# A change to a kernel

A Trainium2 kernel in Tile for eight cores. Each change is traced through the code before it is run; then its result is given, and at the end why.

## The inputs

From the reference program:

~~~python
kernel_name = 'mk_xattn_ffn_d1_seqx_r8_fab4b9'
~~~

The reference program's inputs, by name, type and shape, before any split over the cores:

~~~text
x: bfloat16 [32, 64, 512]
ctx_4096: bfloat16 [32, 64, 512]
L0_ffn_gate_w: bfloat16 [16, 512]
L0_ffn_w_gate_up: bfloat16 [16, 256, 512]
L0_ffn_w_down: bfloat16 [16, 512, 128]
L0_ffn_shared_w_gate_up: bfloat16 [1024, 512]
L0_ffn_shared_w_down: bfloat16 [512, 512]
~~~

## The kernel

This version passes the check below.

~~~python
import ml_dtypes
import numpy as np
from concourse import mybir
from concourse.libnrt import PhysicalAddress, get_dma_mask_from_physical, logical_to_physical_core_id
F32 = mybir.dt.float32
F32R = mybir.dt.float32r
BF = mybir.dt.bfloat16
ACT = mybir.ActivationFunctionType
ALU = mybir.AluOpType
AX = mybir.AxisListType
def input_shard_spec():
    return {
        "x": (("core_a", "core_b", "hbm"), None, None),
        "ctx_4096": (("core_a", "core_b", "hbm"), None, None),
    }
def _round_r(a):
    u = np.ascontiguousarray(a, np.float32).view(np.uint32).astype(np.uint64)
    u = (u + 0x7FF + ((u >> 12) & 1)) & 0xFFFFF000
    return u.astype(np.uint32).view(np.float32)
def _dft(n):
    t = np.arange(n)
    re = [np.cos(2 * np.pi * f * t / n) for f in range(n // 2 + 1)]
    im = [-np.sin(2 * np.pi * f * t / n) for f in range(n // 2 + 1)]
    fwd = np.array(re + im[1 : n // 2])
    swp = np.array(im + re[1 : n // 2])
    s = np.full(n // 2 + 1, 2.0)
    s[0] = s[-1] = 1.0
    c = np.array([s[f] * re[f] / n for f in range(n // 2 + 1)])
    sn = np.array([-s[f] * im[f] / n for f in range(n // 2 + 1)])
    m1 = np.concatenate([c, c[1 : n // 2]])
    m2 = np.concatenate([sn, -sn[1 : n // 2]])
    return fwd, swp, m1, m2
def _consts():
    fwd, swp, m1, m2 = _dft(64)
    two = lambda a: np.kron(np.eye(2), a)
    fq, fs = two(fwd.T), two(swp.T)
    i1, i2 = two(m1), two(m2)
    fw, sw, n1, n2 = _dft(128)
    wf = np.concatenate([fw.T[:64], fw.T[:64]])
    ext = np.zeros((64, 128))
    ext[np.arange(64), np.arange(64)] = 1
    ext[63, 64:] = 1
    vb, vc = ext @ fw.T, ext @ sw.T
    vb, vc = np.concatenate([vb, vb]), np.concatenate([vc, vc])
    z = np.zeros((128, 64))
    g1 = np.concatenate([z, n1[:, :64], z], 1)
    g2 = np.concatenate([z, -n2[:, :64], z], 1)
    first = np.concatenate([fq, fs, i1, i2], 1)
    rest = np.concatenate([vb, vc, wf, g1, g2, np.eye(128)], 1)
    return _round_r(first), _round_r(rest)
class Bank:
    def __init__(self):
        self.users, self.slot, self.busy = 0, None, {}
class Step:
    def __init__(self, eng, dur, fn, deps, banks, prio):
        self.eng, self.dur, self.fn, self.deps, self.banks, self.prio = eng, dur, fn, deps, banks, prio
        self.end = None
class Plan:
    def __init__(self, nbanks):
        self.steps, self.made, self.free = [], {}, [0.0] * nbanks
    def at(self, key, t):
        s = Step("DMA", 0, None, [], [], 0)
        s.end = t
        self.made.setdefault(key, []).append(s)
    def add(self, eng, dur, prio, fn, r="", w="", banks=()):
        deps = [s for k in r.split() for s in self.made[k]]
        s = Step(eng, dur, fn, deps, list(banks), prio)
        s.slack = 2 * prio if prio < 100 else 500 if eng == "PE" else 200 if prio < 300 else 350
        if eng == "PE" and 400 <= prio < 1000:
            s.prio, s.slack = prio - 440, 300
        for b in s.banks:
            b.users += 1
        for k in w.split():
            self.made.setdefault(k, []).append(s)
        self.steps.append(s)
    def order(self, t0):
        free = dict.fromkeys(("PE", "ACT", "DVE", "POOL", "WIRE"), t0)
        todo, out = list(self.steps), []
        while todo:
            best = None
            for s in todo:
                if any(d.end is None for d in s.deps):
                    continue
                t = free[s.eng]
                for d in s.deps:
                    lag = (0 if s.eng == "PE" else 50) if d.eng == s.eng else 215 if d.eng == "PE" else (
                        260 if s.eng == "PE" else 140)
                    if s.eng == "PE" and 60 <= s.prio < 100 and t > 24000:
                        lag += 300
                    t = max(t, d.end + lag)
                for b in s.banks:
                    for e, d in b.busy.items():
                        if e != s.eng:
                            t = max(t, d + (220 if e == "PE" else 110))
                need = sum(b.slot is None for b in s.banks)
                if need:
                    m = sorted(self.free)[need - 1]
                    if m == float("inf"):
                        continue
                    t = max(t, m)
                k = (t + s.slack, s.prio)
                if best is None or k < best[0]:
                    best = (k, s)
            s = best[1]
            t = best[0][0] - s.slack
            for b in s.banks:
                if b.slot is None:
                    b.slot = min(range(len(self.free)), key=lambda i: self.free[i])
                    self.free[b.slot] = float("inf")
                b.users -= 1
            s.end = free[s.eng] = t + s.dur * (1.6 if s.eng == "PE" and t < 13600 else 1)
            for b in s.banks:
                b.busy[s.eng] = s.end
                if b.users == 0:
                    self.free[b.slot] = s.end + 110
            todo.remove(s)
            out.append((t, s))
        return out
def kernel(tc, ins, outs):
    nc = tc.nc
    out = outs[0]
    x, ctx = ins["x"], ins["ctx_4096"]
    c1, c2 = _consts()
    c1d = nc.inline_tensor(c1, name="dft_first")
    c2d = nc.inline_tensor(c2, name="dft_rest")
    sel = np.zeros((16, 16, 128), ml_dtypes.bfloat16)
    sel[np.arange(16), np.arange(16)] = 1.0
    seld = nc.inline_tensor(sel.reshape(16, 2048), name="expert_sel")
    with tc.sbuf_pool(name="const", bufs=1) as cp, tc.sbuf_pool(name="work", bufs=1) as wp, \
            tc.psum_pool(name="psum", bufs=1) as pp:
        xt = cp.tile([128, 2, 512], BF, name="xt")
        ct = cp.tile([128, 2, 512], BF, name="ct")
        k1 = cp.tile([128, 512], F32R, name="k1")
        k2 = cp.tile([128, 128 * 3 + 192 * 2 + 128], F32R, name="k2")
        xv = x.rearrange("(p b) s d -> (b s) p d", p=2)
        cv = ctx.rearrange("(p b) s d -> (b s) p d", p=2)
        selt = cp.tile([16, 16, 128], BF, name="selt")
        fz = cp.tile([128, 256], BF, name="fz")
        nc.vector.memset(fz[:], 0.0)
        warm = cp.tile([128, 1], F32, name="warm")
        with tc.manual_schedule(engines={mybir.EngineType.Activation, mybir.EngineType.SP}):
            nc.sync.dma_start(out=xt[:, 0], in_=xv[:, 0])
            nc.scalar.dma_start(out=ct[:, 0], in_=cv[:, 0])
            nc.sync.dma_start(out=k1[:, 0:256].bitcast(F32), in_=c1d[:, 0:256])
            nc.scalar.activation(warm[:], fz[:, 0:1], ACT.Exp)
            nc.scalar.dma_start(out=k1[:, 256:512].bitcast(F32), in_=c1d[:, 256:512])
            nc.scalar.dma_start(out=ct[:, 1], in_=cv[:, 1])
            nc.sync.dma_start(out=xt[:, 1], in_=xv[:, 1])
            nc.sync.dma_start(out=k2[:].bitcast(F32), in_=c2d[:, :])
            nc.scalar.dma_start(out=selt[:], in_=seld[:, :].rearrange("e (f p) -> e f p", f=16))
        fq, fs, i1, i2 = (k1[:, j * 128 : (j + 1) * 128] for j in range(4))
        vb, vc, wf = (k2[:, j * 128 : (j + 1) * 128] for j in range(3))
        g1, g2 = k2[:, 384:576], k2[:, 576:768]
        identr = k2[:, 768:896]
        gwt_b = cp.tile([128, 4, 16], BF, name="gwt_b")
        wg = cp.tile([128, 4, 4096], BF, name="wg")
        wd = cp.tile([128, 1, 8192], BF, name="wd")
        sg = cp.tile([128, 4, 1024], BF, name="sg")
        sd = cp.tile([128, 4, 512], BF, name="sd")
        gu, dn = ins["L0_ffn_w_gate_up"], ins["L0_ffn_w_down"]
        nc.sync.dma_start_transpose(gwt_b[:], ins["L0_ffn_gate_w"][:, :])
        nc.sync.dma_start_transpose(sg[:], ins["L0_ffn_shared_w_gate_up"][:, :])
        nc.sync.dma_start_transpose(sd[:], ins["L0_ffn_shared_w_down"][:, :])
        for j in range(4):
            nc.sync.dma_start_transpose(
                wg[:, :, j * 1024 : (j + 1) * 1024], gu[4 * j : 4 * j + 4].rearrange("e i h -> (e i) h"))
            nc.sync.dma_start_transpose(
                wd[:, :, j * 2048 : (j + 1) * 2048], dn[4 * j : 4 * j + 4].rearrange("e h i -> (e h) i"))
        cts = nc.dram_tensor("combine_rows", [16, 128], BF)
        plan = Plan(6)
        for key, t in (("x0", 11050), ("c0", 11650), ("k1", 11900), ("k1b", 12300), ("c1", 12950), ("x1", 13300), ("k2", 14400),
                       ("selt", 15000), ("gwb", 15500), ("sg", 17700), ("sd", 19800), ("wg0", 23600), ("wd0", 25400),
                       ("wg1", 29200), ("wd1", 31200), ("wg2", 35200), ("wd2", 37200), ("wg3", 41200), ("wd3", 43200)):
            plan.at(key, t)
        bank = [pp.tile([128, 512], F32, name=f"bank{i}") for i in range(6)]
        x1 = [pp.tile([128, 512], F32, name=f"x1_{p}") for p in range(2)]
        add = plan.add
        V, A, G, T = nc.vector, nc.scalar, nc.gpsimd, nc.tensor
        vec = lambda n, fast=False: 70 + n * (0.53 if fast else 1.04)
        act = lambda n: 70 + n * 0.84
        mmr = lambda n: 45 + n * 0.52
        mhalf = cp.tile([128, 1], F32, name="mhalf")
        G.memset(mhalf[:], -0.5)
        identb = cp.tile([128, 128], BF, name="identb")
        gwt = cp.tile([128, 4, 16], F32R, name="gwt")
        add("POOL", 230, 60, lambda: G.tensor_copy(identb[:], identr.bitcast(F32)), "k2", "identb")
        add("POOL", 180, 200, lambda: G.tensor_copy(gwt[:], gwt_b[:]), "gwb", "gwt")
        def new(name, shape, dt=F32):
            return wp.tile(shape, dt, name=name)
        def stats(p, n, src, r, pr):
            st, mv, rs = new(f"st{p}{n}", [128, 6]), new(f"mv{p}{n}", [128, 2]), new(f"rs{p}{n}", [128, 1])
            add("DVE", 602, pr, lambda: V.bn_stats(st[:], src), r, f"st{p}{n}")
            add("DVE", 75, pr, lambda: V.bn_aggr(mv[:], st[:]), f"st{p}{n}", f"mv{p}{n}")
            add("DVE", 70, pr, lambda: V.tensor_scalar(out=rs[:], in0=mv[:, 1:2], scalar1=1e-5, scalar2=None, op0=ALU.add),
                f"mv{p}{n}", f"ve{p}{n}")
            add("POOL", 505, pr, lambda: G.tensor_tensor(out=rs[:], in0=rs[:], in1=mhalf[:], op=ALU.pow),
                f"ve{p}{n}", f"rs{p}{n}")
            return mv, rs
        def attend(p):
            pr = 10 if p == 0 else 500
            ctr = new(f"ctr{p}", [128, 512], F32R)
            if p == 0:
                add("ACT", 520, pr, lambda: A.copy(ctr[:], ct[:, p]), f"c{p}", f"ctr{p}")
            else:
                add("DVE", 330, pr, lambda: V.tensor_copy(ctr[:], ct[:, p]), f"c{p}", f"ctr{p}")
            mv, rs = stats(p, 0, xt[:, p], f"x{p}", pr)
            q, fr = new(f"q{p}", [128, 512], F32R), new(f"fr{p}", [128, 128], F32R)
            add("DVE", 400, pr, lambda: V.tensor_scalar(out=q[:], in0=xt[:, p], scalar1=mv[:, 0:1], scalar2=None,
                                                        op0=ALU.subtract), f"mv{p}0", f"q{p}")
            add("DVE", 200, pr, lambda: V.tensor_scalar(out=fr[:], in0=fq.bitcast(F32), scalar1=rs[:], scalar2=None,
                                                        op0=ALU.mult), f"rs{p}0 k1", f"fr{p}")
            pv = new(f"pv{p}", [128, 2, 2, 2, 256], F32R)
            kbc = pv[:, 1].rearrange("c a b n -> c a (b n)").bitcast(F32)
            prd = pv[:, 0].rearrange("c a b n -> c a (b n)")
            for h in range(2):
                sl = slice(256 * h, 256 * h + 256)
                kb, qb = Bank(), Bank()
                def keys(kb=kb, sl=sl):
                    for i, f in enumerate((fq, fs)):
                        T.matmul(bank[kb.slot][:, 256 * i : 256 * i + 256], f, ctr[:, sl], start=True, stop=True)
                add("PE", 2 * mmr(256), pr + 1, keys, f"ctr{p} k1", f"kp{p}{h}", [kb])
                add("PE", mmr(256), pr, lambda qb=qb, sl=sl: T.matmul(
                    bank[qb.slot][:, 0:256], fr[:], q[:, sl], start=True, stop=True), f"q{p} fr{p}", f"qa{p}{h}", [qb])
                add("ACT", act(512), pr, lambda h=h, kb=kb: A.copy(kbc[:, h], bank[kb.slot][:]), f"kp{p}{h}", f"kbc{p}{h}", [kb])
                add("DVE", 602, pr, lambda sl=sl, h=h, qb=qb: V.tensor_tensor(
                    out=prd[:, :, sl], in0=bank[qb.slot][:, 0:256].unsqueeze(1).to_broadcast([128, 2, 256]),
                    in1=kbc[:, h].rearrange("c (i n) -> c i n", i=2), op=ALU.mult),
                    f"qa{p}{h} kbc{p}{h}", f"pr{p}{h}", [qb])
            m8, d8, nm = new(f"m8{p}", [128, 8, 8]), new(f"d8{p}", [128, 8, 8]), new(f"nm{p}", [128, 8])
            ee, mk, z = new(f"ee{p}", [128, 8, 64]), new(f"mk{p}", [128, 8, 64]), new(f"z{p}", [128, 8])
            w, wt = new(f"w{p}", [128, 8, 64], F32R), new(f"wt{p}", [128, 512], F32R)
            vbc = new(f"vbc{p}", [128, 2, 2, 512])
            cb_ = [Bank(), Bank()]
            co = lambda h: bank[cb_[h].slot][:, 0:256].rearrange("c (g t) -> c g t", g=4)
            for h in range(2):
                for c in range(2):
                    def corr(h=h, c=c):
                        o, cb = bank[cb_[h].slot][:, 128 * c : 128 * c + 128], 2 * h + c
                        T.matmul(o, prd[:, 0, cb * 128 : cb * 128 + 128], i1, start=True, stop=False)
                        T.matmul(o, prd[:, 1, cb * 128 : cb * 128 + 128], i2, start=False, stop=True)
                    add("PE", 2 * mmr(128), pr, corr, f"pr{p}{h} k1b", f"co{p}{h}", [cb_[h]])
            for h in range(2):
                g4 = slice(4 * h, 4 * h + 4)
                def top(h=h):
                    for g in range(4):
                        V.max(out=m8[:, 4 * h + g], in_=co(h)[:, g])
                add("DVE", 524, pr, top, f"co{p}{h}", f"m8{p}{h}", [cb_[h]])
                add("DVE", 75, pr - 40, lambda g4=g4: V.tensor_scalar(
                    out=nm[:, g4], in0=m8[:, g4, 0], scalar1=-1.0, scalar2=None, op0=ALU.mult), f"m8{p}{h}", f"nm{p}{h}")
                for u in range(2):
                    def expo(h=h, u=u):
                        for g in (2 * u, 2 * u + 1):
                            A.activation(ee[:, 4 * h + g], co(h)[:, g], ACT.Exp, bias=nm[:, 4 * h + g : 4 * h + g + 1])
                    add("ACT", 397, pr + h, expo, f"nm{p}{h} co{p}{h}", f"ee{p}{h}", [cb_[h]])
            add("DVE", 135, pr - 40, lambda: V.tensor_tensor(
                out=d8[:], in0=m8[:], in1=nm[:].unsqueeze(2).to_broadcast([128, 8, 8]), op=ALU.add), f"nm{p}0 nm{p}1", f"d8{p}")
            add("ACT", 150, pr - 40, lambda: A.activation(d8[:], d8[:], ACT.Exp), f"d8{p}", f"e8{p}")
            def norm():
                V.reduce_sum(z[:], d8[:], axis=AX.X)
                V.reciprocal(z[:], z[:])
            add("DVE", 270, pr + 1, norm, f"e8{p}", f"z{p}")
            for h in range(2):
                g4 = slice(4 * h, 4 * h + 4)
                add("DVE", 335, pr + 3 - 3 * h, lambda g4=g4, h=h: V.tensor_tensor(
                    out=mk[:, g4], in0=co(h), in1=m8[:, g4, 7:8].to_broadcast([128, 4, 64]), op=ALU.is_ge),
                    f"m8{p}{h}", f"mk{p}{h}", [cb_[h]])
                far = p == 1 or h == 0
                add("POOL" if far else "DVE", 570 if far else 335, pr + 2, lambda g4=g4, e=G if far else V: e.tensor_tensor(
                    out=mk[:, g4], in0=mk[:, g4], in1=z[:, g4].unsqueeze(2).to_broadcast([128, 4, 64]), op=ALU.mult),
                    f"z{p} mk{p}{h}", f"mz{p}{h}")
                add("DVE", 335, pr, lambda g4=g4: V.tensor_tensor(out=w[:, g4], in0=mk[:, g4], in1=ee[:, g4], op=ALU.mult),
                    f"mz{p}{h} ee{p}{h}", f"w{p}{h}")
            for b in range(2):
                for i, f in enumerate((vb, vc)):
                    k = Bank()
                    add("PE", mmr(512), pr + 35, lambda b=b, f=f, k=k: T.matmul(
                        bank[k.slot][:], f[b * 64 : b * 64 + 64], ctr[b * 64 : b * 64 + 64], start=True, stop=True),
                        f"ctr{p} k2" + ((f" vcp{2 * b + i - 1}" if b + i else " pv000") if p else ""), f"vp{p}{b}{i}", [k])
                    add("ACT", act(512), pr + 100, lambda b=b, i=i, k=k: A.copy(vbc[:, b, i], bank[k.slot][:]),
                        f"vp{p}{b}{i}", f"vbc{p}{b}" + (f" vcp{2 * b + i}" if p else ""), [k])
            add("PE", 280, pr + 30, lambda: T.matmul(x1[p][:], identb[:], xt[:, p], start=True, stop=True),
                f"identb x{p} w{p}0", f"res{p}")
            for h in range(2):
                sl = slice(256 * h, 256 * h + 256)
                k, s = Bank(), [Bank(), Bank()]
                def trans(h=h, k=k):
                    for c in range(2):
                        T.matmul(bank[k.slot][:, 128 * c : 128 * c + 128],
                                 w[:, 4 * h + 2 * c : 4 * h + 2 * c + 2, :].rearrange("c b t -> c (b t)"), identr,
                                 start=True, stop=True)
                add("PE", 2 * mmr(128), pr, trans, f"w{p}{h} k2", f"wp{p}{h}", [k])
                add("ACT", act(256), pr, lambda sl=sl, k=k: A.copy(wt[:, sl], bank[k.slot][:, 0:256]),
                    f"wp{p}{h}", f"wt{p}{h}", [k])
                for b in range(2):
                    add("PE", mmr(256), pr, lambda b=b, s=s, sl=sl: T.matmul(
                        bank[s[b].slot][:, 0:256], wf[b * 64 : b * 64 + 64], wt[b * 64 : b * 64 + 64, sl],
                        start=True, stop=True), f"wt{p}{h}", f"ws{p}{h}{b}", [s[b]])
                for b in range(2):
                    if h + b < 2:
                        add("DVE", 602, pr, lambda s=s, b=b, h=h, sl=sl: V.tensor_tensor(
                            out=pv[:, h, b], in0=bank[s[b].slot][:, 0:256].unsqueeze(1).to_broadcast([128, 2, 256]),
                            in1=vbc[:, b, :, sl], op=ALU.mult), f"ws{p}{h}{b} vbc{p}{b}", f"pv{p}{h}{b}", [s[b]])
                    else:
                        wsb = new(f"wsb{p}", [128, 256])
                        add("ACT", act(256), pr, lambda s=s, b=b, wsb=wsb: A.copy(wsb[:], bank[s[b].slot][:, 0:256]),
                            f"ws{p}{h}{b}", f"wsb{p}", [s[b]])
                        add("POOL", 1220, pr, lambda b=b, h=h, sl=sl, wsb=wsb: G.tensor_tensor(
                            out=pv[:, h, b], in0=wsb[:].unsqueeze(1).to_broadcast([128, 2, 256]),
                            in1=vbc[:, b, :, sl], op=ALU.mult), f"wsb{p} vbc{p}{b}", f"pv{p}{h}{b}")
            for turn, (h, b) in enumerate(((1, 0), (0, 0), (0, 1), (1, 1))):
                def back(b=b, h=h):
                    lo, sl = 64 - 64 * b, slice(256 * h, 256 * h + 256)
                    for i, g in enumerate((g1, g2)):
                        T.matmul(x1[p][:, sl], g[:, lo : lo + 128], pv[:, h, b, i], start=False,
                                 stop=(b == 1 and i == 1), skip_group_check=True)
                add("PE", 2 * mmr(256), pr, back, f"pv{p}{h}{b} res{p}" + "".join(f" bk{p}{k}" for k in range(turn)),
                    f"xa{p} bk{p}{turn}")
            mv1, rs1 = stats(p, 1, x1[p][:], f"xa{p}", pr)
            ng, dg = new(f"ng{p}", [128, 1]), new(f"dg{p}", [128, 128], F32R)
            xc = new(f"xc{p}", [128, 512], F32R)
            xTr, xTb = new(f"xTr{p}", [128, 4, 128], F32R), new(f"xTb{p}", [128, 4, 128], BF)
            add("DVE", 70, pr, lambda: V.tensor_scalar(out=ng[:], in0=mv1[:, 0:1], scalar1=-1.0, scalar2=None, op0=ALU.mult),
                f"mv{p}1", f"ng{p}")
            add("DVE", 200, pr, lambda: V.tensor_scalar(out=dg[:], in0=identr.bitcast(F32), scalar1=rs1[:], scalar2=None,
                                                        op0=ALU.mult), f"rs{p}1", f"dg{p}")
            for h in range(2):
                sl = slice(256 * h, 256 * h + 256)
                k = Bank()
                add("ACT", act(256) + 60, pr, lambda sl=sl: A.activation(xc[:, sl], x1[p][:, sl], ACT.Identity, bias=ng[:]),
                    f"ng{p}", f"xc{p}{h}")
                def trans2(h=h, k=k):
                    for c in range(2):
                        cb = 2 * h + c
                        T.matmul(bank[k.slot][:, 128 * c : 128 * c + 128], xc[:, cb * 128 : cb * 128 + 128], dg[:],
                                 start=True, stop=True)
                add("PE", 2 * mmr(128), pr, trans2, f"xc{p}{h} dg{p}", f"tp{p}{h}", [k])
                tp = lambda k=k: bank[k.slot][:, 0:256].rearrange("c (k t) -> c k t", k=2)
                add("ACT", act(256), pr, lambda h=h, tp=tp: A.copy(xTb[:, 2 * h : 2 * h + 2], tp()),
                    f"tp{p}{h}", f"xTb{p}", [k])
                add("DVE", 335, pr + 1, lambda h=h, tp=tp: V.tensor_copy(xTr[:, 2 * h : 2 * h + 2], tp()),
                    f"tp{p}{h} xTb{p}", f"xTr{p}", [k])
            return xTr, xTb
        def route(p, xTr):
            pr = 50 if p == 0 else 550
            lb, tb = Bank(), Bank()
            def logits():
                for cb in range(4):
                    T.matmul(bank[lb.slot][:, 0:16], xTr[:, cb], gwt[:, cb], start=(cb == 0), stop=(cb == 3))
            add("PE", 300, pr, logits, f"xTr{p} gwt", f"lp{p}", [lb])
            lg, r8, nm = new(f"lg{p}", [128, 16]), new(f"r8{p}", [128, 8]), new(f"rn{p}", [128, 1])
            ex, cu, sm = new(f"ex{p}", [128, 16]), new(f"cu{p}", [128, 16]), new(f"sm{p}", [128, 1])
            cm, cT = new(f"cm{p}", [128, 16], F32R), new(f"cT{p}", [16, 128], BF)
            cbt = new(f"cbt{p}", [128, 16, 128], BF)
            def best():
                V.tensor_copy(lg[:], bank[lb.slot][:, 0:16])
                V.max(out=r8[:], in_=lg[:])
                V.tensor_scalar(out=nm[:], in0=r8[:, 0:1], scalar1=-1.0, scalar2=None, op0=ALU.mult)
            add("DVE", 330, pr, best, f"lp{p}", f"rm{p}", [lb])
            add("ACT", 200, pr, lambda: A.activation(ex[:], lg[:], ACT.Exp, bias=nm[:]), f"rm{p}", f"re{p}")
            def combine():
                V.scalar_tensor_tensor(out=cu[:], in0=lg[:], scalar=r8[:, 1:2], in1=ex[:],
                                       op0=ALU.is_ge, op1=ALU.mult, accum_out=sm[:])
                V.reciprocal(sm[:], sm[:])
                V.tensor_scalar(out=cm[:], in0=cu[:], scalar1=sm[:], scalar2=None, op0=ALU.mult)
            add("DVE", 560, pr, combine, f"re{p}", f"cm{p}")
            add("PE", 150, pr, lambda: T.matmul(bank[tb.slot][0:16, 0:128], cm[:], identr, start=True, stop=True),
                f"cm{p} k2", f"tq{p}", [tb])
            add("DVE", 200, pr, lambda: V.tensor_copy(cT[:], bank[tb.slot][0:16, 0:128]), f"tq{p}", f"cT{p}", [tb])
            if p == 1:
                add("ACT", 745, pr, lambda: A.dma_start(out=cts[:, :], in_=cT[:]), f"cT{p}", "store")
                add("WIRE", 2000, pr, lambda: None, "store", "stored")
                add("ACT", 745, pr, lambda: A.dma_start(
                    out=cbt[:].rearrange("c e t -> c (e t)"), in_=cts[:, :].rearrange("e t -> (e t)").partition_broadcast(128)),
                    "stored", "load")
                add("WIRE", 3600, pr, lambda: None, "load", " ".join(f"cbt{p}{h}" for h in range(4)))
                return cbt
            for h in range(4):
                k = Bank()
                def spread(h=h, k=k):
                    for e in range(4):
                        T.matmul(bank[k.slot][:, 128 * e : 128 * e + 128], selt[:, 4 * h + e], cT[:], start=True, stop=True)
                add("PE", 280, pr + h, spread, f"cT{p} selt", f"sp{p}{h}", [k])
                add("ACT", act(512), pr + h, lambda h=h, k=k: A.copy(
                    cbt[:, 4 * h : 4 * h + 4], bank[k.slot][:].rearrange("c (e t) -> c e t", e=4)),
                    f"sp{p}{h}", f"cbt{p}{h}", [k])
            return cbt
        def ffn(p, xTb, cbt):
            base = 100 if p == 0 else 1000
            acts = [new(f"a{p}{j}", [128, 2, 128], BF) for j in range(10)]
            hb = Bank()
            for j in range(10):
                pr, c = base + 10 * j, (j - 2) // 2
                k, box = Bank(), {}
                gv = lambda i, k=k: bank[k.slot][:].rearrange("c (u g t) -> c u g t", u=2, g=2)[:, :, i]
                for u in range(2):
                    def hidden(u=u, j=j, k=k):
                        n = 2 * j + u
                        for gate in range(2):
                            for i in range(4):
                                if n < 4:
                                    l = sg[:, i, gate * 512 + n * 128 : gate * 512 + n * 128 + 128]
                                else:
                                    o = (n - 4) * 256 + gate * 128
                                    l = wg[:, i, o : o + 128]
                                T.matmul(bank[k.slot][:, 256 * u + 128 * gate : 256 * u + 128 * gate + 128], l, xTb[:, i],
                                         start=(i == 0), stop=(i == 3))
                    add("PE", 540, pr, hidden, f"xTb{p} " + ("sg" if j < 2 else f"wg{c}"), f"gp{p}{j}", [k])
                def gate_(box=box, gv=gv):
                    box["th"] = wp.tile([128, 2, 128], F32, name="th", bufs=4)
                    A.activation(box["th"][:], gv(0), ACT.Tanh, scale=0.5)
                add("ACT", 290, pr, gate_, f"gp{p}{j}", f"th{p}{j}", [k])
                def silu(box=box, gv=gv):
                    box["t1"] = wp.tile([128, 2, 128], F32, name="t1", bufs=4)
                    V.scalar_tensor_tensor(out=box["t1"][:], in0=box["th"][:], scalar=1.0, in1=gv(0), op0=ALU.add, op1=ALU.mult)
                add("DVE", 340, pr, silu, f"th{p}{j}", f"t1{p}{j}", [k])
                def glu(box=box, gv=gv, j=j):
                    if j < 2:
                        o = acts[j]
                    else:
                        o = box["g"] = wp.tile([128, 2, 128], BF, name="glu", bufs=6)
                    V.scalar_tensor_tensor(out=o[:], in0=box["t1"][:], scalar=0.5, in1=gv(1), op0=ALU.mult, op1=ALU.mult)
                add("DVE", 340, pr, glu, f"t1{p}{j}", f"gl{p}{j}", [k])
                if j >= 2:
                    add("DVE", 205, pr, lambda box=box, j=j: V.tensor_tensor(
                        out=acts[j][:], in0=box["g"][:], in1=cbt[:, 2 * j - 4 : 2 * j - 2], op=ALU.mult),
                        f"gl{p}{j} cbt{p}{c}", f"a{p}{j}")
                else:
                    plan.made[f"a{p}{j}"] = plan.made[f"gl{p}{j}"]
            for j in range(10):
                pr, c = base + 10 * j, (j - 2) // 2
                for h in range(1 if p == 0 else 2):
                    def down(j=j, h=h):
                        for u in range(2):
                            n = 2 * j + u
                            r = sd[:, n] if n < 4 else wd[:, 0, (n - 4) * 512 : (n - 3) * 512]
                            if p == 0:
                                T.matmul(x1[p][:], acts[j][:, u], r, start=False, stop=(n == 19), skip_group_check=True)
                            elif h == 0:
                                T.matmul(bank[hb.slot][:, 0:256], acts[j][:, u], r[:, 0:256], start=(n == 0), stop=(n == 19))
                            else:
                                T.matmul(x1[p][:, 256:512], acts[j][:, u], r[:, 256:512], start=False, stop=(n == 19),
                                         skip_group_check=True)
                    wk = ("sd" if j < 2 else f"wd{c}") + (f" dn{p}{h}{j - 1}" if j else "")
                    if p == 0:
                        add("PE", 540, pr + 25, down, f"a{p}{j} {wk} xa{p}", f"dn{p}0 dn{p}{h}{j}")
                    else:
                        add("PE", 280, 2000 + 100 * h + j, down, f"a{p}{j} {wk} gp{p}7", f"dn{p}{h} dn{p}{h}{j}", [hb] if h == 0 else [])
            if p == 0:
                add("ACT", act(512), 90, lambda: A.copy(res[0][:], x1[0][:]), "dn00", "res_0")
            else:
                x1s = new("x1s", [128, 256])
                add("ACT", act(256), 600, lambda: A.copy(x1s[:], x1[1][:, 0:256]), "xa1", "x1s")
                add("DVE", 340, 90, lambda: V.tensor_tensor(out=res[1][:], in0=bank[hb.slot][:, 0:256], in1=x1s[:], op=ALU.add),
                    "dn10 x1s", "res_1", [hb])
                add("ACT", act(256), 90, lambda: A.copy(res[2][:], x1[1][:, 256:512]), "dn11", "res_2")
        widths = (512, 256, 256)
        res = [cp.tile([128, n], BF, name=f"res{i}") for i, n in enumerate(widths)]
        every = [cp.tile([128, 8, n], BF, name=f"every{i}") for i, n in enumerate(widths)]
        outv = out.rearrange("(r p b) s d -> p (b s) r d", r=8, p=2)
        dst = [outv[0], outv[1][:, :, 0:256], outv[1][:, :, 256:512]]
        def gather(cc, i):
            for arm in tc.SwitchCoreId([mybir.EngineType.Pool, mybir.EngineType.SP], n=128):
                rank = arm.logical % 8
                if rank:
                    target = logical_to_physical_core_id(arm.logical - rank, arm.node_id_4)
                    to = PhysicalAddress.from_phys(target)
                    cc.remote_dma(every[i][:, rank], res[i][:], remote_sem=cc.sems[i], pid=to.pnc,
                                  routing_id=to.rid,
                                  dma_engine_mask=get_dma_mask_from_physical(arm.pa.phys, target))
                else:
                    if i == 0:
                        cc.wait_entry_barrier(synchronizes=[e[:] for e in every])
                    nc.sync.dma_start(out=dst[i][:, 0], in_=res[i][:])
                    cc.wait_inc(cc.sems[i], 3 * 16 + 4 * 8, acquire=[every[i][:]])
                    nc.sync.dma_start(out=dst[i][:, 1:8], in_=every[i][:, 1:8])
        tr0 = attend(0)
        cbt0 = route(0, tr0[0])
        ffn(0, tr0[1], cbt0)
        tr1 = attend(1)
        cbt1 = route(1, tr1[0])
        ffn(1, tr1[1], cbt1)
        order = plan.order(9000.0)
        warm_until = plan.made["res1"] + plan.made["gp00"]
        marks = {plan.made[f"res_{i}"][0]: i for i in range(3)}
        pe_free, warming, share = 9500.0, True, 0.63
        with tc.manual_schedule(engines={mybir.EngineType.PE, mybir.EngineType.DVE, mybir.EngineType.Activation,
                                         mybir.EngineType.Pool}):
            def emit(t, s):
                nonlocal pe_free, warming, share
                if s.eng == "PE":
                    warming = warming and s not in warm_until
                    if warming:
                        gap = t - pe_free + (120 if 16500 < t < 20500 and t - pe_free > 200 else 0)
                        for _ in range(int(share * gap / 135)):
                            T.matmul(x1[1][:, 0:256], fz[:, 0:128], fz[:], start=True, stop=True)
                        share = 1.0 if t < 20500 else 0.9
                    pe_free = s.end
                s.fn()
            late = next(n for n, (t, _) in enumerate(order) if t > 44500)
            for t, s in order[:late]:
                emit(t, s)
            with tc.collective(replica_groups=[list(range(8))], shared_outs=[e[:] for e in every], sems=3) as cc:
                for t, s in order[late:]:
                    emit(t, s)
                    if s in marks:
                        gather(cc, marks[s])
~~~

## The check

Each version is built for the chip and then run in the instruction-level simulator with its race detector on. The run must end, and the outputs must be finite and agree with the reference within bounds. A version can fail by a data race, a semaphore race, a deadlock, NaN or inf, wrong values, a read of memory that it has not written, or a refusal by the build. The simulator fills memory that was never written with NaN and refuses most reads of bytes that still belong to an earlier tile. Tile gives a tile its slot at its first write; tiles of one tag take their slots in the order in which the code first writes them, while other ready work may be reordered; a deadlock over slots is found when the kernel is built. The race detector takes semaphore waits and drains, with what follows from them, as order. Queue order serves between TensorE's matmuls and transposes, except in the row-tile case below; on another engine it does not order a compute instruction's write after an earlier compute instruction's read, whatever the distance. It also counts as data races, when nothing orders them, two engines on one PSUM bank and 32-partition quadrant, reads included; two matmuls from different row tiles of one tiling mode into one bank and quadrant; and two Pool instructions in which different Q7 cores both read or both write the same 16 partitions, the cores being counted from each operand's start partition. A wait on an engine's compute instruction covers its earlier compute instructions. Most reads of SBUF or PSUM bytes last written under another tensor's name are refused, padding included.

## Change 1, to the kernel above

~~~diff
--- before.py
+++ after.py
@@ -218,7 +218,7 @@
                 def keys(kb=kb, sl=sl):
                     for i, f in enumerate((fq, fs)):
                         T.matmul(bank[kb.slot][:, 256 * i : 256 * i + 256], f, ctr[:, sl], start=True, stop=True)
-                add("PE", 2 * mmr(256), pr + 1, keys, f"ctr{p} k1", f"kp{p}{h}", [kb])
+                add("PE", 2 * mmr(256), pr + 1, keys, f"ctr{p} k1" + (f" qa{p}0" if h else ""), f"kp{p}{h}", [kb])
                 add("PE", mmr(256), pr, lambda qb=qb, sl=sl: T.matmul(
                     bank[qb.slot][:, 0:256], fr[:], q[:, sl], start=True, stop=True), f"q{p} fr{p}", f"qa{p}{h}", [qb])
                 add("ACT", act(512), pr, lambda h=h, kb=kb: A.copy(kbc[:, h], bank[kb.slot][:]), f"kp{p}{h}", f"kbc{p}{h}", [kb])
~~~

### Trace

1. The only hunk changes one `add` in `attend(p)`. The `keys` step gets the read string `f"ctr{p} k1" + (f" qa{p}0" if h else "")`, so for h=1 it gains the planner key `qa{p}0`. No tile, shape, dtype, semaphore, pool tag or matmul operand changes. Indirectly, the emission order and the slots given to `Bank` objects can change.

2. Does the key exist when it is read? `add` evaluates `self.made[k]` at once. At h=0 the `keys` step reads `ctr0 k1`, and the next `add` writes `qa00`. At h=1 the string is `ctr0 k1 qa00`, already made. For p=1 it is `ctr1 k1 qa10`, made the same way. The strings split cleanly thanks to the leading blank. No KeyError.

3. Can the new edge close a dependency cycle? `qa{p}0` reads `q{p} fr{p}`, which come from `mv{p}0`, `rs{p}0` and `k1`, hence from `x{p}`. None reads `kp{p}1`. The edge points from an earlier-added step to a later one, and so does every other edge, so the graph stays acyclic.

4. What does the order become for p=0? `c0` 11650 plus 140 starts the ACT copy at 11790, ending 12310; keys h=0 start near 12570 and last 2*178*1.6 = 570, to about 13140. The chain `bn_stats` 11190-11792, `bn_aggr` to 11917, `ve` to 12037, Pool `pow` 12177-12682, `fr` 12822-13022 lets `qa00` start near 13282. Formerly keys h=1 (13140+22) came first; now `qa00` runs 13282-13567. Next `qa01` (slack 20) beats keys h=1 (slack 22), and keys h=1 follow near 13850. The product for h=0 starts earlier, the one for h=1 a little later.

5. Can the planner find nothing to place, leaving `best` as None? A wedge needs held banks whose release needs another bank. `qb` waits on `kbc`, so on a `kb`. The four `s` banks wait on `vbc`, so on a `vp` bank. At p=0 two `qb` are held out of six, leaving room for `kb`; by `ws00` all p=0 `qb` are released, and `vp0` steps become possible at `k2` 14400, well before any `w00`. For p=1, `vp1` steps are chained behind `pv000` and each other. Two `qb1` plus four `s` of p=0 would matter only with `vp0` unfinished, which these times rule out. The new edge removes a bank holder early (kb h=1) and adds no hold.

6. Are reused PSUM banks still ordered? A slot is reissued only after `b.users == 0`, so the next matmul is emitted after the last reader, on the same `bank[...]` tile; the language's dependency tracking adds the waits and serialises same-bank engine pairs. Does a row-tile pair meet? `vb[b*64...]` and `wf[b*64...]` use 64-row tiles for b=0 and 1, but each has its own `Bank`, and reuse passes through an ACT or DVE read. Closed by `k = Bank()` and `s = Bank(), Bank()`.

7. Are accumulation bits disturbed? The `keys` pair writes columns 0:256 and 256:512, each `start=True, stop=True`; the second clears bits, not data, as the Trainium skill states for PSUM. `qa` has another bank. Interposing `qa00` splits no open group. Warm matmuls write `x1[1]` and stop at `res1` or `gp00`, before data lives there.

8. Rotating tags: could a shifted plan stall a slot? `glu` has 6 buffers; p=1 makes eight, j=2..9, and their reader waits for `cbt1`. A seventh `glu` ahead of the first reader on DVE would be a deadlock. Glu j=8 needs `wg3` at 41200. `cbt1` costs about 745+2000+745+3600 after `cT1`, so `cT1` must come by roughly 34000. The attention of p=1 starts filling gaps from about 13090; the edge moves one 0.2-0.3 us step there, so the margin looks safe, though the complete greedy order is not worked through. For `th` and `t1`, the reader is on DVE with no wait back on a later ACT step.

9. Is `res_0` still after `late`? `wd3` at 43200 plus 260, then two 540 ns downs and 215, gives at least 44755 > 44500, independent of the early change. `gather` stays inside the collective.

10. Weighing: the change adds one acyclic ordering edge, and the values are unchanged. The riskiest item is the reshuffled bank slots and the `glu` rotation; the first closes through `self.free[b.slot] = s.end + 110` only at zero users, the second through the `wg3` arrival. The forecast is a pass.

Verdict before the run: it passes the check (chance of passing: 91 in 100).

### Result

The version deadlocked.

~~~text
concourse.bass_interp.DeadlockException: Deadlock detected!
Tile glu_1191 (needed by I-1192, InstTensorScalarPtr from kernel.py::421) is waiting for a slot of tag 'glu' (without tag= or offset=, a tile's tag is its name) of pool 'work' (bufs=6); all of that tag's slots are held by glu_1068, glu_1090, glu_1103, glu_1135, glu_1147, glu_1169.
If the tiles on a line above must be live at the same time, raise bufs= for their tag or give some of them another tag.
Core 0, ins I-1197, InstTensorTensor from kernel.py::424 deadlocked waiting for instruction I-1192, InstTensorScalarPtr from kernel.py::421 to start in instruction I-1197
Core 0, ins I-1200, InstTensorTensor from kernel.py::424 deadlocked waiting for instruction I-1197, InstTensorTensor from kernel.py::424 to start in instruction I-1200
Core 0, ins I-1201, InstTensorTensor from kernel.py::424 deadlocked waiting for instruction I-1200, InstTensorTensor from kernel.py::424 to start in instruction I-1201
Core 0, ins I-1205, InstMatmult from kernel.py::439 deadlocked waiting for instruction I-1197, InstTensorTensor from kernel.py::424 to complete in instruction I-1205
Core 0, ins I-1206, InstMatmult from kernel.py::439 deadlocked waiting for instruction I-1197, InstTensorTensor from kernel.py::424 to complete in instruction I-1206
Core 0, ins I-1206, InstMatmult from kernel.py::439 deadlocked waiting for instruction I-1205, InstMatmult from kernel.py::439 to start in instruction I-1206
Core 0, ins I-1208, InstMatmult from kernel.py::439
~~~

## Trying a fix

The message says that glu_1191, first written by I-1192 (line 421, `glu`), finds all six `glu` slots held. I-1197 (line 424, the multiply by `cbt`) cannot start because I-1192 has not; the later lines queue behind it, and the message is cut. Under `manual_schedule` DVE keeps the planner's order. The multiply waits for `cbt{p}{c}`, but `glu` does not, and `Plan` counts no slots of this tag. Core 1 of the plan's two halves, p=1, makes eight such tiles; likely most of the held ones are its own. The added ` qa{p}0` key shifted the greedy order so that a seventh write precedes the reader which frees a slot. Step 8 judged that margin safe. A repair can remove this wait in any order: `acts[j]` is unique, so it can hold the value and be scaled in place.

~~~diff
--- before.py
+++ after.py
@@ -415,13 +415,9 @@
                 add("DVE", 340, pr, silu, f"th{p}{j}", f"t1{p}{j}", [k])
                 def glu(box=box, gv=gv, j=j):
-                    if j < 2:
-                        o = acts[j]
-                    else:
-                        o = box["g"] = wp.tile([128, 2, 128], BF, name="glu", bufs=6)
-                    V.scalar_tensor_tensor(out=o[:], in0=box["t1"][:], scalar=0.5, in1=gv(1), op0=ALU.mult, op1=ALU.mult)
+                    V.scalar_tensor_tensor(out=acts[j][:], in0=box["t1"][:], scalar=0.5, in1=gv(1), op0=ALU.mult, op1=ALU.mult)
                 add("DVE", 340, pr, glu, f"t1{p}{j}", f"gl{p}{j}", [k])
                 if j >= 2:
-                    add("DVE", 205, pr, lambda box=box, j=j: V.tensor_tensor(
-                        out=acts[j][:], in0=box["g"][:], in1=cbt[:, 2 * j - 4 : 2 * j - 2], op=ALU.mult),
+                    add("DVE", 205, pr, lambda j=j: V.tensor_tensor(
+                        out=acts[j][:], in0=acts[j][:], in1=cbt[:, 2 * j - 4 : 2 * j - 2], op=ALU.mult),
                         f"gl{p}{j} cbt{p}{c}", f"a{p}{j}")
                 else:
~~~

The tag `glu` disappears, so no planner order can exhaust it, and 3 KiB per partition is freed. Shape, BF rounding and arithmetic stay the same; the in-place multiply reads and writes equal positions, as `mk` already does, and `down` still follows it through `a{p}{j}`. The remaining risk is a hidden stall on `th` or `t1`, four buffers each, or in the shifted bank order. Neither has a reader tied to `cbt`, so a pass is expected. Chance of passing: 88 in 100.

The patched version was refused by the build.

~~~text
[INTERNAL_ERROR] [NCC_INLA001] Unhandled exception with message: === BIR verification failed ===
Reason: Instruction output is consumed by FP32r matmult I-285 but is not rounded to FP32r
Instruction: I-273
Opcode: TensorCopy
Instruction Source: (TensorCopy: I-273)Source Kernel "test_kernel:timed_kernel"File "kernel.py",line 224
~~~

### A second try, on top of the first

The slot deadlock over `glu` is gone, so the first cause holds, and the build now reaches a second fault that it hid. I-273, line 224, is the ACT copy into `kbc`, an F32 view of `pv[:, 1]` in an F32R tile. I-285 is likely a `corr` matmul on `prd`, the other half of `pv`; its own writer rounds. Formerly both `kbc` copies came before the first product. With ` qa{p}0` the h=1 keys start near 13850 and their copy near 14600, after the h=0 product starts near 14000 but before `corr` reads it. Likely the verifier takes that unrounded copy, the latest write to the tile, as the matmul's source, though the bytes differ. The repair can keep unrounded data out of `pv`: an F32 tile for `kbc` keeps the precision, whereas rounding the copy could alter top-8 choices.

~~~diff
--- before.py
+++ after.py
@@ -211,5 +211,5 @@
                                                         op0=ALU.mult), f"rs{p}0 k1", f"fr{p}")
             pv = new(f"pv{p}", [128, 2, 2, 2, 256], F32R)
-            kbc = pv[:, 1].rearrange("c a b n -> c a (b n)").bitcast(F32)
+            kbc = new(f"kbc{p}", [128, 2, 512])
             prd = pv[:, 0].rearrange("c a b n -> c a (b n)")
             for h in range(2):
~~~

Only rounding writers then touch `pv`, so no order of copies can trip the verifier, and the values are unchanged. Two new tiles of 4 KiB bring the total from about 192 to about 200 KiB per partition, under the roughly 208 usable. The planner's order is untouched, and the reuse of `pv[:, 1]` for keys and products disappears. What remains is the inferred verifier rule and a simulation not yet reached, with `th`, `t1` and bank order under it. Chance of passing: 82 in 100.

The patched version passed the check.

The run confirms both patches together, though not on a chip; the first alone was refused by the build, and the second was not run alone. They cure the faults and keep the added edge; the cost is 8 KiB for `kbc`, less 3 KiB for `glu`. "Core 1 of the plan's two halves, p=1" is wrong: p=1 is the second half of each core's rows. "their copy near 14600" should be about 14423. The owners of the held tiles, I-285's role and the verifier's rule were inferred. `th` and `t1` also rotate unmodelled.

## Why change 1 failed

The deciding rule, from the message and the code, is that writes beyond a tag's slots must not precede, in fixed engine order, the read that frees one. The lines of `glu` stand unchanged in the passing kernel. There the planned order put a freeing read before any write that had to wait for it, since that build passed; nothing in `Plan` enforced this.

The second fault has a rule of its own: as the message puts it, and though the DMAs that fill `k1` and `k2` through F32 views pass, what an FP32r matmul consumes from a copy such as I-273 must be written rounded to FP32r. The bytes that `corr` reads always were. The refusal and the pass after `kbc` left `pv` fit a build check that looks at the whole tile. Before the change, both `kbc` copies came before the first product. By the planner's numbers the h=1 copy started near 13925 and that product near 14103.

On a chip. The build stops while the instructions are being ordered, so no program exists and nothing reaches a chip.

The trace in hindsight. Step 8 reached the right place and closed it on an estimate: "so the margin looks safe, though the complete greedy order is not worked through". It set a deadline of about 34000 for `cT1` but never computed when `cT1` ends. The 7090 ns it summed also omits five 140 ns lags (7790 in all) and any queueing on ACT. The missing `cT1` time was the decisive gap.

It also sized the effect as one step of 0.2-0.3 us moved in the attention of p=1. By step 4's own times, the p=0 keys for h=1 now start at 13852 and end near 14208, against 13140 and 13710 before: about 0.5 us later at the end, and all later greedy choices may move. `order` is deterministic and its durations are printed, so continuing it to the DVE order of `gl18` and the `a12` multiply would have tested the margin. Step 10 repeated the unproved closure. For `th` and `t1`, step 8 looked only at what their readers wait for directly, not at what the planned DVE order puts ahead of them; that did not cause this failure.

Step 4 also stopped before placing the h=1 copy, which now falls after the start of the h=0 product, and no step asked what an F32 view inside an F32R tile does. The patched version gives the view its own tile. Step 5 says that the four `s` banks wait on `vbc`; only three do, since the bank for h=1, b=1 is released by the ACT copy into `wsb`. That slip did not cause the failure.

To carry over. When a dependency edge changes a planned order on manually scheduled engines, and the planner does not model a rotating tag's slots, work out whether each write that needs a reused slot still follows the read that releases it. An estimated arrival time for one side alone does not settle it. Check as well whether rounded and unrounded writers share a tile that feeds an FP32r matmul.
